# A change to a kernel

A Trainium2 kernel in Tile. Each change is traced through the code before it is run; then its result is given, and at the end why.

## The reference

~~~python
import numpy as np
import jax
import jax.numpy as jnp
def _softmax(x, axis=-1):
    return jax.nn.softmax(x, axis=axis)
def _gelu(x):
    return jax.nn.gelu(x, approximate=True)
def _silu(x):
    return jax.nn.silu(x)
def _sigmoid(x):
    return jax.nn.sigmoid(x)
def _layernorm(x, axis=-1, eps=1e-05):
    m = jnp.mean(x, axis=axis, keepdims=True)
    v = jnp.var(x, axis=axis, keepdims=True)
    return (x - m) / jnp.sqrt(v + eps)
def _scatter_add(tgt, idx, src, axis=0):
    return tgt.at[idx].add(src)
def _segment_sum(src, seg, n):
    return jax.ops.segment_sum(src, seg, n)
kernel_name = 'mk_gnn_ffn_d1_gnn_r8_33d9b1'
def setup_inputs(seed: int=0):
    np.random.seed(seed)
    _w = jnp.asarray
    def _rec_inputs():
        import jax
        import jax.numpy as jnp
        _gk = jax.random.key(seed)
        x = -0.0002117 + 1 * jax.random.normal(jax.random.fold_in(_gk, 1), (6250, 512), jnp.float32)
        _s = jax.random.randint(jax.random.fold_in(_gk, 2), (50000,), 0, 6250, jnp.int32)
        _d = jax.random.randint(jax.random.fold_in(_gk, 3), (50000,), 0, 6250, jnp.int32)
        _loop = jnp.arange(6250, dtype=jnp.int32)
        src = jnp.concatenate([_s, _d, _loop])
        dst = jnp.concatenate([_d, _s, _loop])
        _o = jnp.argsort(dst, stable=True)
        src = src[_o]
        dst = dst[_o]
        return (x, src, dst)
    x, src, dst = _rec_inputs()
    def _L0_gnn_setup():
        import jax, jax.numpy as jnp
        import numpy as np
        N, E, D = (6250, 50000, 512)
        EPS = 1e-05
        key = jax.random.key(seed)
        ks = jax.random.split(key, 5)
        scale = 1.0 / np.sqrt(D)
        x = jax.random.normal(ks[0], (N, D), dtype=jnp.float32)
        edge_index = jax.random.randint(ks[1], (2, E), 0, N, dtype=jnp.int32)
        W_l = jax.random.normal(ks[2], (D, D), dtype=jnp.float32) * scale
        b_l = jnp.zeros((D,), dtype=jnp.float32)
        W_r = jax.random.normal(ks[3], (D, D), dtype=jnp.float32) * scale
        gamma = jnp.ones((D,), dtype=jnp.float32)
        beta = jnp.zeros((D,), dtype=jnp.float32)
        return {'x': x, 'edge_index': edge_index, 'W_l': W_l, 'b_l': b_l, 'W_r': W_r, 'gamma': gamma, 'beta': beta}
    _L0_gnn_all = _L0_gnn_setup()
    _L0_gnn_in = {k: v for k, v in _L0_gnn_all.items() if k in ('W_l', 'b_l', 'W_r', 'gamma', 'beta')}
    del _L0_gnn_all
    def _L0_ffn_setup():
        import jax, jax.numpy as jnp
        import numpy as np
        D, H, E, K = (512, 256, 8, 2)
        EPS = 1e-05
        def _ln(x, g, b):
            m = jnp.mean(x, axis=-1, keepdims=True)
            v = jnp.var(x, axis=-1, keepdims=True)
            return (x - m) * jax.lax.rsqrt(v + EPS) * g + b
        key = jax.random.key(seed)
        ks = jax.random.split(key, 12)
        s = 0.02
        return {'x': jax.random.normal(ks[0], (2, 256, D), jnp.float32), 'Wg1': jax.random.normal(ks[1], (D, 2 * E), jnp.float32) * s, 'bg1': jnp.zeros((2 * E,), jnp.float32), 'Wg2': jax.random.normal(ks[2], (2 * E, E), jnp.float32) * s, 'bg2': jnp.zeros((E,), jnp.float32), 'W1': jax.random.normal(ks[3], (E, D, H), jnp.float32) * s, 'b1': jnp.zeros((E, H), jnp.float32), 'g1': jnp.ones((E, H), jnp.float32), 'be1': jnp.zeros((E, H), jnp.float32), 'W2': jax.random.normal(ks[4], (E, H, H), jnp.float32) * s, 'b2': jnp.zeros((E, H), jnp.float32), 'g2': jnp.ones((E, H), jnp.float32), 'be2': jnp.zeros((E, H), jnp.float32), 'W3': jax.random.normal(ks[5], (E, H, D), jnp.float32) * s, 'b3': jnp.zeros((E, D), jnp.float32)}
    _L0_ffn_all = _L0_ffn_setup()
    _L0_ffn_in = {k: v for k, v in _L0_ffn_all.items() if k in ('Wg1', 'bg1', 'Wg2', 'bg2', 'W1', 'b1', 'g1', 'be1', 'W2', 'b2', 'g2', 'be2', 'W3', 'b3')}
    del _L0_ffn_all
    return {'x': x, 'src': src, 'dst': dst, 'L0_gnn_W_l': _L0_gnn_in['W_l'], 'L0_gnn_b_l': _L0_gnn_in['b_l'], 'L0_gnn_W_r': _L0_gnn_in['W_r'], 'L0_gnn_gamma': _L0_gnn_in['gamma'], 'L0_gnn_beta': _L0_gnn_in['beta'], 'L0_ffn_Wg1': _L0_ffn_in['Wg1'], 'L0_ffn_bg1': _L0_ffn_in['bg1'], 'L0_ffn_Wg2': _L0_ffn_in['Wg2'], 'L0_ffn_bg2': _L0_ffn_in['bg2'], 'L0_ffn_W1': _L0_ffn_in['W1'], 'L0_ffn_b1': _L0_ffn_in['b1'], 'L0_ffn_g1': _L0_ffn_in['g1'], 'L0_ffn_be1': _L0_ffn_in['be1'], 'L0_ffn_W2': _L0_ffn_in['W2'], 'L0_ffn_b2': _L0_ffn_in['b2'], 'L0_ffn_g2': _L0_ffn_in['g2'], 'L0_ffn_be2': _L0_ffn_in['be2'], 'L0_ffn_W3': _L0_ffn_in['W3'], 'L0_ffn_b3': _L0_ffn_in['b3']}
def reference(x, src, dst, L0_gnn_W_l, L0_gnn_b_l, L0_gnn_W_r, L0_gnn_gamma, L0_gnn_beta, L0_ffn_Wg1, L0_ffn_bg1, L0_ffn_Wg2, L0_ffn_bg2, L0_ffn_W1, L0_ffn_b1, L0_ffn_g1, L0_ffn_be1, L0_ffn_W2, L0_ffn_b2, L0_ffn_g2, L0_ffn_be2, L0_ffn_W3, L0_ffn_b3):
    import jax
    import jax.numpy as jnp
    def _L0_gnn_ref(x, edge_index, W_l, b_l, W_r, gamma, beta):
        import jax, jax.numpy as jnp
        import numpy as np
        N, E, D = (6250, 50000, 512)
        EPS = 1e-05
        n = x.shape[0]
        src, dst = (edge_index[0], edge_index[1])
        agg = jax.ops.segment_sum(x[src], dst, num_segments=n)
        cnt = jax.ops.segment_sum(jnp.ones((src.shape[0],), x.dtype), dst, num_segments=n)
        mean_agg = agg / jnp.maximum(cnt, 1.0)[:, None]
        h = mean_agg @ W_l.T + b_l + x @ W_r.T
        mu = jnp.mean(h, axis=0)
        var = jnp.var(h, axis=0)
        h = (h - mu) * jax.lax.rsqrt(var + EPS) * gamma + beta
        return jax.nn.relu(h) + x
    def _L0_ffn_ref(x, Wg1, bg1, Wg2, bg2, W1, b1, g1, be1, W2, b2, g2, be2, W3, b3):
        import jax, jax.numpy as jnp
        import numpy as np
        D, H, E, K = (512, 256, 8, 2)
        EPS = 1e-05
        def _ln(x, g, b):
            m = jnp.mean(x, axis=-1, keepdims=True)
            v = jnp.var(x, axis=-1, keepdims=True)
            return (x - m) * jax.lax.rsqrt(v + EPS) * g + b
        B, S, d = x.shape
        t = x.reshape(-1, d)
        logits = jax.nn.gelu(t @ Wg1 + bg1, approximate=False) @ Wg2 + bg2
        gates_full = jax.nn.softmax(logits, axis=-1)
        topv, topi = jax.lax.top_k(gates_full, K)
        topv = topv / jnp.sum(topv, axis=-1, keepdims=True)
        cw = jnp.sum(jax.nn.one_hot(topi, E, dtype=t.dtype) * topv[..., None], axis=1)
        h = jnp.einsum('td,edh->eth', t, W1) + b1[:, None, :]
        h = jax.nn.gelu(_ln(h, g1[:, None, :], be1[:, None, :]), approximate=False)
        h = jnp.einsum('eth,ehg->etg', h, W2) + b2[:, None, :]
        h = jax.nn.gelu(_ln(h, g2[:, None, :], be2[:, None, :]), approximate=False)
        o = jnp.einsum('eth,eho->eto', h, W3) + b3[:, None, :]
        out = jnp.einsum('te,eto->to', cw, o)
        return out.reshape(B, S, -1)
    edge_index = jnp.stack([src, dst])
    x = x + _L0_gnn_ref(_layernorm(x, axis=-1), edge_index, L0_gnn_W_l, L0_gnn_b_l, L0_gnn_W_r, L0_gnn_gamma, L0_gnn_beta)
    x = x + _L0_ffn_ref(_layernorm(x, axis=-1)[None], L0_ffn_Wg1, L0_ffn_bg1, L0_ffn_Wg2, L0_ffn_bg2, L0_ffn_W1, L0_ffn_b1, L0_ffn_g1, L0_ffn_be1, L0_ffn_W2, L0_ffn_b2, L0_ffn_g2, L0_ffn_be2, L0_ffn_W3, L0_ffn_b3)[0]
    return x
_drawn_inputs = setup_inputs
def setup_inputs(seed=0):
    import zlib
    import numpy as np
    out = dict(_drawn_inputs(seed))
    spreads = {'L0_gnn_b_l': (0.0, 0.8),
     'L0_gnn_gamma': (1.0, 0.2),
     'L0_gnn_beta': (0.0, 0.1),
     'L0_ffn_bg1': (0.0, 0.28),
     'L0_ffn_bg2': (0.0, 0.1),
     'L0_ffn_b1': (0.0, 0.545),
     'L0_ffn_g1': (1.0, 0.6),
     'L0_ffn_be1': (0.0, 0.8),
     'L0_ffn_b2': (0.0, 0.1),
     'L0_ffn_g2': (1.0, 0.6),
     'L0_ffn_be2': (0.0, 0.8),
     'L0_ffn_b3': (0.0, 0.1)}
    factors = {}
    for name, (base, spread) in spreads.items():
        noise = np.random.default_rng([zlib.crc32(name.encode()), seed]).standard_normal(out[name].shape)
        drawn = base * np.exp(spread * noise) if base else spread * noise
        out[name] = jnp.asarray(drawn.astype(out[name].dtype))
    for name, factor in factors.items():
        out[name] = (out[name] * factor).astype(out[name].dtype)
    return out
~~~

## The kernel

This version passes the check below. Parts that the changes do not touch are left out, as marked.

~~~python
from contextlib import ExitStack
import concourse.bass as bass
import concourse.tile as tile
from concourse import mybir
from concourse.bass import ds
from concourse.masks import make_identity
from concourse._compat import with_exitstack
F32 = mybir.dt.float32
I32 = mybir.dt.int32
AF = mybir.ActivationFunctionType
OP = mybir.AluOpType
AX = mybir.AxisListType
PSUM = bass.MemoryType.PSUM
DRAM = bass.MemoryType.DRAM
P = 128
EPS = 1e-5
OOB = 65536.0
def bcast_rows(ap, n):
    return bass.AP(tensor=ap.tensor, offset=ap.offset, ap=[[0, P], [1, n]])
@with_exitstack
def gnn_moe_kernel(ctx: ExitStack, tc: tile.TileContext, x, src, dst, wlT, b_l, wrT, gamma, beta,
                   wg1, bg1, wg2, bg2, w1, b1, g1T, be1T, w2, b2, g2T, be2T, w3, b3, out):
    nc = tc.nc
    N, D = x.shape
    NE = src.shape[0]
    E, _, H = w1.shape
    GH = wg1.shape[1]
    KD = D // P
    KH = H // P
    NT = -(-N // P)
    NP = NT * P
    NC = -(-NE // P)
    NB = -(-NC // P)
    HEAD = NP
    TRASH = HEAD + NB * P
    ROWS = TRASH + P
    W = D + 1
    assert D == 512 and H == 256 and N < OOB and ROWS < OOB
    def rows(t):
        return min(P, N - t * P)
    const = ctx.enter_context(tc.tile_pool(name="const", bufs=1))
    dram = ctx.enter_context(tc.tile_pool(name="dram", bufs=1, space=DRAM))
    y_d = dram.tile([NP, D], F32, name="y_d")
    agg_d = dram.tile([ROWS, W], F32, name="agg_d")
    d_d = dram.tile([NP, D], F32, name="d_d")
    ident = const.tile([P, P], F32, name="ident")
    make_identity(nc, ident)
    ones = const.tile([P, P], F32, name="ones")
    nc.vector.memset(ones, 1.0)
    mhalf = const.tile([P, E], F32, name="mhalf")
    nc.vector.memset(mhalf, -0.5)
    mr = const.tile([P, NT, 2], F32, name="mr")
    bn_a = const.tile([P, D], F32, name="bn_a")
    bn_b = const.tile([P, D], F32, name="bn_b")
    w1s = const.tile([P, KD, E, H], F32, name="w1s")
    def layernorm_stats(pool, src_tile, mv):
        st = pool.tile([P, 6], F32, name="st")
        nc.vector.bn_stats(st, src_tile)
        nc.vector.bn_aggr(mv, st)
        nc.vector.tensor_scalar(mv[:, 1:2], mv[:, 1:2], EPS, None, op0=OP.add)
        nc.gpsimd.tensor_tensor(mv[:, 1:2], mv[:, 1:2], mhalf[:, 0:1], op=OP.pow)
    with ExitStack() as gnn:
        big = gnn.enter_context(tc.tile_pool(name="big", bufs=1))
        edge = gnn.enter_context(tc.tile_pool(name="edge", bufs=1))
        first = ExitStack()
        prep = first.enter_context(tc.tile_pool(name="prep", bufs=1))
        work = first.enter_context(tc.tile_pool(name="rows", bufs=2))
        ps = gnn.enter_context(tc.tile_pool(name="ps", bufs=2, space=PSUM))
        wl = prep.tile([P, KD, D], F32, name="wl")
        wr = big.tile([P, KD, D], F32, name="wr")
        blb = big.tile([P, D], F32, name="blb")
        nc.sync.dma_start(wl, wlT.rearrange("(k p) o -> p k o", p=P))
        zero = prep.tile([P, W], F32, name="zero")
        nc.vector.memset(zero, 0.0)
        agg_v = agg_d.rearrange("(n p) c -> p n c", p=P)
        xn_T = []
        for t in range(NT):
            r = rows(t)
            xt = work.tile([P, D], F32, name="xt", bufs=4)
            if r < P:
                nc.vector.memset(xt, 0.0)
            nc.sync.dma_start(xt[:r], x[t * P:t * P + r, :])
            if t == 2:
                nc.sync.dma_start(wr, wrT.rearrange("(k p) o -> p k o", p=P))
                nc.sync.dma_start(blb, bcast_rows(b_l, D))
            layernorm_stats(work, xt, mr[:, t, :])
            nc.vector.tensor_scalar(xt, xt, mr[:, t, 0:1], mr[:, t, 1:2], op0=OP.subtract, op1=OP.mult)
            pt = ps.tile([P, KD, P], F32, name="pt")
            for k in range(KD):
                nc.tensor.transpose(pt[:, k, :], xt[:, k * P:(k + 1) * P], ident)
            xT = big.tile([P, KD, P], F32, name=f"xT{t}")
            xn_T.append(xT)
            nc.scalar.copy(xT, pt)
            py = ps.tile([P, D], F32, name="py")
            for k in range(KD):
                nc.tensor.matmul(py, xT[:, k, :], wl[:, k, :], start=(k == 0), stop=(k == KD - 1))
            yt = work.tile([P, D], F32, name="yt", bufs=3)
            nc.vector.tensor_copy(yt, py)
            nc.sync.dma_start(y_d[t * P:(t + 1) * P, :], yt)
        dst_i = prep.tile([P, NB, P], I32, name="dst_i")
        src_i = prep.tile([P, NB, P], I32, name="src_i")
        last_i = prep.tile([P, NB], I32, name="last_i")
        nc.vector.memset(dst_i, int(OOB))
        nc.vector.memset(src_i, 0)
        nc.vector.memset(last_i, -1)
        nfull, tail = NE // P, NE % P
        for tl, v in ((dst_i, dst), (src_i, src)):
            g0 = nfull // P
            nc.sync.dma_start(tl[:, :g0, :], v[:g0 * P * P].rearrange("(g p e) -> p g e", p=P, e=P))
            if nfull > g0 * P:
                nc.sync.dma_start(tl[:nfull - g0 * P, g0, :],
                                  v[g0 * P * P:nfull * P].rearrange("(p e) -> p e", e=P))
            if tail:
                q = nfull - g0 * P
                nc.sync.dma_start(tl[q:q + 1, g0, :tail],
                                  v[nfull * P:].rearrange("(p e) -> p e", p=1))
        with nc.allow_non_contiguous_dma(reason="one element of each chunk"):
            for g in range(NB):
                lo = 1 if g == 0 else 0
                hi = min(P, NC - g * P)
                nc.sync.dma_start(last_i[lo:hi, g:g + 1],
                                  bass.AP(tensor=dst.tensor, offset=dst.offset + (g * P + lo) * P - 1,
                                          ap=[[P, hi - lo], [1, 1]]))
        for n0 in range(0, ROWS // P, 19):
            n1 = min(ROWS // P, n0 + 19)
            nc.sync.dma_start(agg_v[:, n0:n1, :], zero[:, None, :].to_broadcast([P, n1 - n0, W]))
        for k in range(KD):
            nc.sync.dma_start(w1s[:, k], w1[:, k * P:(k + 1) * P, :].rearrange("e p h -> p e h"))
        dst_f = prep.tile([P, NB, P], F32, name="dst_f")
        idx_f = prep.tile([P, NB, P], F32, name="idx_f")
        last_f = prep.tile([P, NB], F32, name="last_f")
        nc.vector.tensor_copy(dst_f, dst_i)
        nc.vector.tensor_copy(last_f, last_i)
        desc = prep.tile([P, NB + 1], F32, name="desc")
        ug = prep.tile([P, P], F32, name="ug")
        for g in range(NB):
            nc.vector.tensor_tensor(ug[:, 1:], dst_f[:, g, :P - 1], dst_f[:, g, 1:], op=OP.is_gt)
            nc.vector.tensor_tensor(ug[:, 0:1], last_f[:, g:g + 1], dst_f[:, g, 0:1], op=OP.is_gt)
            nc.vector.tensor_reduce(desc[:, g:g + 1], ug, AX.X, OP.add)
        nc.vector.tensor_reduce(desc[:, NB:], desc[:, :NB], AX.X, OP.add)
        pu = ps.tile([P, 1], F32, name="pt")
        nc.tensor.matmul(pu, ones, desc[:, NB:], start=True, stop=True)
        bad = edge.tile([P, 2], F32, name="bad")
        bad_i = edge.tile([P, 1], I32, name="bad_i")
        nc.vector.tensor_scalar(bad[:, 0:1], pu, 0.5, None, op0=OP.is_gt)
        nc.vector.tensor_scalar(bad[:, 1:2], bad[:, 0:1], OOB, None, op0=OP.mult)
        nc.vector.tensor_copy(bad_i, bad[:, 0:1])
        eq = prep.tile([P, P], F32, name="eq")
        hd = prep.tile([P, 2], F32, name="hd")
        chunk_i = prep.tile([P, NB], I32, name="chunk_i")
        nc.gpsimd.iota(chunk_i, pattern=[[P, NB]], base=HEAD, channel_multiplier=1)
        chunk_f = prep.tile([P, NB], F32, name="chunk_f")
        nc.vector.tensor_copy(chunk_f, chunk_i)
        for g in range(NB):
            nc.vector.tensor_tensor(eq[:, 1:], dst_f[:, g, 1:], dst_f[:, g, :P - 1], op=OP.is_equal)
            nc.vector.tensor_tensor(eq[:, 0:1], dst_f[:, g, 0:1], last_f[:, g:g + 1], op=OP.is_equal)
            nc.vector.scalar_tensor_tensor(idx_f[:, g, 1:], eq[:, 1:], OOB, dst_f[:, g, 1:],
                                           op0=OP.mult, op1=OP.add)
# ... lines 159 to 161 left out
            nc.vector.tensor_scalar(idx_f[:, g, :], idx_f[:, g, :], bad[:, 1:2], None, op0=OP.add)
# ... lines 163 to 165 left out
        scol = edge.tile([P, NB * P], I32, name="scol")
        icol = edge.tile([P, NB * P], I32, name="icol")
        for g in range(NB):
            for a, b in ((src_f, scol), (dst_f, dcol), (idx_f, icol)):
                pc = ps.tile([P, P], F32, name="pt")
                nc.tensor.transpose(pc, a[:, g, :], ident)
                nc.vector.tensor_copy(b[:, g * P:(g + 1) * P], pc)
# ... lines 173 to 176 left out
        work = second.enter_context(tc.tile_pool(name="chunks", bufs=2))
        def z_unit(t):
            pz = ps.tile([P, D], F32, name="py")
            for k in range(KD):
                nc.tensor.matmul(pz, xn_T[t][:, k, :], wr[:, k, :], start=(k == 0), stop=(k == KD - 1))
            nc.vector.tensor_add(xn_T[t].rearrange("p k q -> p (k q)"), pz, blb)
        def same(col):
            p = ps.tile([P, P], F32, name="pt")
            nc.tensor.transpose(p, col.to_broadcast([P, P]), ident)
            return p
        nz = 0
        for c in range(NC):
            xg = work.tile([P, D], F32, name="xg", bufs=6)
            nc.gpsimd.indirect_dma_start(
                out=xg, out_offset=None, in_=y_d[:, :],
                in_offset=bass.IndirectOffsetOnAxis(ap=scol[:, c:c + 1], axis=0))
            pd = same(dcol[:, c:c + 1])
            res = work.tile([P, W], F32, name="res", bufs=4)
            m = work.tile([P, P], F32, name="m", bufs=3)
            nc.vector.tensor_scalar(m, pd, dcol[:, c:c + 1], None, op0=OP.is_equal, op1=OP.add,
                                    accum_out=res[:, D:])
            pa = ps.tile([P, D], F32, name="pa")
            nc.tensor.matmul(pa, m, xg, start=True, stop=True)
            nc.scalar.copy(res[:, :D], pa)
            st = nc.gpsimd.indirect_dma_start(
                out=agg_d[:, :], out_offset=bass.IndirectOffsetOnAxis(ap=icol[:, c:c + 1], axis=0),
                in_=res, in_offset=None, bounds_check=ROWS - 1, oob_is_err=False)
            tc.declare_no_dep(st.ins, group="runs", reason="every row is written by one chunk")
            tc.add_to_no_dep_group("runs", st.ins)
            if (c + 1) * NT >= (nz + 1) * NC and nz < NT:
                z_unit(nz)
                nz += 1
        jrow = edge.tile([P, P], I32, name="jrow")
        nc.gpsimd.iota(jrow, pattern=[[1, P]], base=0, channel_multiplier=-1)
        before = edge.tile([P, P], F32, name="before")
        nc.vector.tensor_copy(before, jrow)
        nc.vector.tensor_scalar(before, before, 0.0, None, op0=OP.is_lt)
        trash_i = edge.tile([P, 1], I32, name="trash_i")
        nc.gpsimd.iota(trash_i, pattern=[[0, 1]], base=TRASH, channel_multiplier=1)
        trash = edge.tile([P, 1], F32, name="trash")
        nc.vector.tensor_copy(trash, trash_i)
        def merged(dcolumn, rows_in, width, cnt_out, pd, pa):
            m = work.tile([P, P], F32, name="m", bufs=3)
            nc.vector.tensor_scalar(m, pd, dcolumn, None, op0=OP.is_equal, op1=OP.add,
# ... lines 221 to 223 left out
            nc.vector.scalar_tensor_tensor(mb, m, 1.0, before, op0=OP.mult, op1=OP.mult,
# ... lines 225 to 227 left out
        for g in range(NB):
# ... lines 229 to 232 left out
            ixi = work.tile([P, 2], I32, name="ixi")
            nc.vector.tensor_scalar(ix[:, 0:1], dc, float(N), None, op0=OP.min)
            pd = same(dc)
            pa = ps.tile([P, D], F32, name="pa")
            junk = work.tile([P, 1], F32, name="junk")
            m, earlier = merged(dc, hrow, W, junk, pd, pa)
            pcnt = ps.tile([P, 1], F32, name="pt")
            nc.tensor.matmul(pcnt, m, hrow[:, D:], start=True, stop=True)
            nc.vector.scalar_tensor_tensor(ix[:, 1:2], earlier[:, 0:1], OOB, dc, op0=OP.mult, op1=OP.add)
            nc.vector.tensor_copy(ixi, ix)
            old = work.tile([P, W], F32, name="old")
            nc.gpsimd.indirect_dma_start(
                out=old, out_offset=None, in_=agg_d[:, :],
                in_offset=bass.IndirectOffsetOnAxis(ap=ixi[:, 0:1], axis=0))
            nc.vector.tensor_add(old[:, :D], old[:, :D], pa)
            nc.vector.tensor_add(old[:, D:], old[:, D:], pcnt)
            nc.gpsimd.indirect_dma_start(
                out=agg_d[:, :], out_offset=bass.IndirectOffsetOnAxis(ap=ixi[:, 1:2], axis=0),
                in_=old, in_offset=None, bounds_check=ROWS - 1, oob_is_err=False)
        flag = nc.values_load(bad_i[0:1, 0:1], skip_runtime_bounds_check_because="it is 0 or 1")
        with tc.If(flag > 0):
            with tc.For_i(0, NC, 1) as i:
                dc = work.tile([P, 1], F32, name="fdc", bufs=1)
                sc = work.tile([P, 1], I32, name="fsc", bufs=1)
                nc.vector.tensor_copy(dc, dcol[:, ds(i, 1)])
                nc.vector.tensor_copy(sc, scol[:, ds(i, 1)])
                xg = work.tile([P, D], F32, name="xg", bufs=6)
                nc.gpsimd.indirect_dma_start(
                    out=xg, out_offset=None, in_=y_d[:, :],
                    in_offset=bass.IndirectOffsetOnAxis(ap=sc[:, 0:1], axis=0))
                pd = same(dc)
                res = work.tile([P, W], F32, name="res", bufs=4)
                pa = ps.tile([P, D], F32, name="pa")
                _, earlier = merged(dc, xg, D, res[:, D:], pd, pa)
                nc.scalar.copy(res[:, :D], pa)
                fx = work.tile([P, 3], F32, name="fx", bufs=1)
                fi = work.tile([P, 1], I32, name="fi", bufs=1)
                nc.vector.tensor_scalar(fx[:, 0:1], earlier[:, 0:1], 0.5, None, op0=OP.is_gt)
                nc.vector.tensor_scalar(fx[:, 1:2], dc, OOB, None, op0=OP.is_ge)
# ... lines 272 to 275 left out
                nc.gpsimd.indirect_dma_start(
                    out=agg_d[:, :], out_offset=bass.IndirectOffsetOnAxis(ap=fi[:, 0:1], axis=0),
                    in_=res, in_offset=None, compute_op=OP.add)
        second.close()
        work = gnn.enter_context(tc.tile_pool(name="nodes", bufs=2))
        shift = work.tile([P, D], F32, name="shift", bufs=1)
        p1 = ps.tile([P, D], F32, name="p1", bufs=1)
        p2 = ps.tile([P, D], F32, name="p2", bufs=1)
        for t in range(NT):
            r = rows(t)
            at = work.tile([P, W], F32, name="at", bufs=3)
            nc.sync.dma_start(at, agg_d[t * P:(t + 1) * P, :])
            rc = work.tile([P, 2], F32, name="rc")
            nc.vector.tensor_scalar(rc[:, 0:1], at[:, D:], 1.0, None, op0=OP.max)
            nc.vector.reciprocal(rc[:, 1:2], rc[:, 0:1])
            nc.vector.scalar_tensor_tensor(at[:, :D], at[:, :D], rc[:, 1:2],
                                           xn_T[t].rearrange("p k q -> p (k q)"),
                                           op0=OP.mult, op1=OP.add)
            if t == 0:
                pm = ps.tile([P, D], F32, name="py")
                nc.tensor.matmul(pm, ones, at[:, :D], start=True, stop=True)
                nc.scalar.mul(shift, pm, 1.0 / P)
            dt = work.tile([P, D], F32, name="dt", bufs=3)
            nc.vector.tensor_sub(dt, at[:, :D], shift)
            sq = work.tile([P, D], F32, name="sq")
            nc.scalar.activation(sq, dt, AF.Square)
            nc.tensor.matmul(p1, ones[:r], dt[:r], start=(t == 0), stop=(t == NT - 1))
            nc.tensor.matmul(p2, ones[:r], sq[:r], start=(t == 0), stop=(t == NT - 1))
            nc.sync.dma_start(d_d[t * P:(t + 1) * P, :], dt)
        gb = work.tile([P, 2, D], F32, name="gb", bufs=1)
        nc.sync.dma_start(gb[:, 0, :], bcast_rows(gamma, D))
        nc.sync.dma_start(gb[:, 1, :], bcast_rows(beta, D))
        mean = work.tile([P, D], F32, name="mean", bufs=1)
        var = work.tile([P, D], F32, name="var", bufs=1)
        nc.scalar.mul(mean, p1, 1.0 / N)
        nc.scalar.mul(var, p2, 1.0 / N)
        nc.vector.tensor_mul(bn_a, mean, mean)
        nc.vector.tensor_sub(var, var, bn_a)
        nc.vector.tensor_scalar(var, var, 0.0, EPS, op0=OP.max, op1=OP.add)
        nc.gpsimd.tensor_tensor(var, var, mhalf[:, 0:1].to_broadcast([P, D]), op=OP.pow)
# ... lines 316 to 322 stand in the diff
    wg1s = wts.tile([P, KD, GH], F32, name="wg1s")
    nc.sync.dma_start(wg1s, wg1.rearrange("(k p) g -> p k g", p=P))
    bg1s = wts.tile([GH, 1], F32, name="bg1s")
    nc.sync.dma_start(bg1s, bg1.rearrange("(p o) -> p o", o=1))
# ... lines 327 to 360 stand in the diff
        if r < P:
            nc.vector.memset(xt, 0.0)
# ... lines 363 to 512 stand in the diff
    from concourse.bass_utils import run_bass_kernel_spmd as run
    a = {k: np.asarray(v) for k, v in inputs.items()}
    E, H = a["L0_ffn_g1"].shape
    def columns(v):
        return v.reshape(E * H // P, P).T
    g, f = "L0_gnn_", "L0_ffn_"
    args = {
        "x": a["x"], "src": a["src"], "dst": a["dst"],
        "wlT": a[g + "W_l"].T, "b_l": a[g + "b_l"], "wrT": a[g + "W_r"].T,
        "gamma": a[g + "gamma"], "beta": a[g + "beta"],
        "wg1": a[f + "Wg1"], "bg1": a[f + "bg1"], "wg2": a[f + "Wg2"], "bg2": a[f + "bg2"],
        "w1": a[f + "W1"], "b1": a[f + "b1"].reshape(-1),
        "g1T": columns(a[f + "g1"]), "be1T": columns(a[f + "be1"]),
        "w2": a[f + "W2"], "b2": a[f + "b2"].reshape(-1),
        "g2T": columns(a[f + "g2"]), "be2T": columns(a[f + "be2"]),
        "w3": a[f + "W3"], "b3": a[f + "b3"],
    }
    nc = bacc.Bacc("TRN2", target_bir_lowering=False, num_devices=1)
    arrays, aps = {}, []
    for name, v in args.items():
        v = np.ascontiguousarray(v)
        arrays[f"in_{name}"] = v
        aps.append(nc.dram_tensor(f"in_{name}", v.shape, mybir.dt.from_np(v.dtype), kind="ExternalInput").ap())
    aps.append(nc.dram_tensor("out_0", a["x"].shape, F32, kind="ExternalOutput").ap())
# ... lines 537 to 540 left out
~~~

## The check

Each version is built for the chip and then run in the instruction-level simulator with its race detector on. The run must end, and the outputs must be finite and agree with the reference within bounds. A version can fail by a data race, a semaphore race, a deadlock, NaN or inf, wrong values, a read of memory that it has not written, or a refusal by the build. The simulator fills memory that was never written with NaN and refuses most reads of bytes that still belong to an earlier tile. Tile gives a tile its slot at its first write; tiles of one tag take their slots in the order in which the code first writes them, while other ready work may be reordered; a deadlock over slots is found when the kernel is built.

## Change 1, to the kernel above

~~~diff
--- before.py
+++ after.py
@@ -316,7 +316,15 @@
         nc.vector.tensor_mul(bn_a, var, gb[:, 0, :])
         nc.vector.tensor_mul(mean, mean, bn_a)
         nc.vector.tensor_sub(bn_b, gb[:, 1, :], mean)
-    GT = 4
+    NG = 3
+    ends = [-(-NT * q // NG) for q in range(NG + 1)]
+    groups = [list(range(ends[q], ends[q + 1])) for q in range(NG)]
+    GMAX = max(len(g) for g in groups)
+    slots = [(2 * P * len(g) + E * (P - 1)) // P for g in groups]
+    SMAX = max(slots)
+    xs_d = [dram.tile([n * P, D], F32, name=f"xs_d{q}") for q, n in enumerate(slots)]
+    os_d = [dram.tile([n * P, D], F32, name=f"os_d{q}") for q, n in enumerate(slots)]
+    x1_d = dram.tile([NP, D], F32, name="x1_d")
     wts = ctx.enter_context(tc.tile_pool(name="wts", bufs=1))
     sb = ctx.enter_context(tc.tile_pool(name="sb", bufs=2))
     ps = ctx.enter_context(tc.tile_pool(name="ps2", bufs=2, space=PSUM))
@@ -327,34 +335,52 @@
     wg2s = wts.tile([GH + 1, E], F32, name="wg2s")
     nc.sync.dma_start(wg2s[:GH], wg2)
     nc.sync.dma_start(wg2s[GH:], bg2.rearrange("(o p) -> o p", o=1))
-    b1s = wts.tile([P, E * H], F32, name="b1s")
-    nc.sync.dma_start(b1s, bcast_rows(b1, E * H))
-    gbe = wts.tile([P, 4, E * KH], F32, name="gbe")
+    gbe = wts.tile([P, E, 4, KH], F32, name="gbe")
     for j, a in enumerate((g1T, be1T, g2T, be2T)):
-        nc.sync.dma_start(gbe[:, j, :], a)
+        nc.sync.dma_start(gbe[:, :, j, :], a.rearrange("p (e k) -> p e k", k=KH))
+    b1s = wts.tile([P, E, H], F32, name="b1s")
+    nc.sync.dma_start(b1s.rearrange("p e h -> p (e h)"), bcast_rows(b1, E * H))
     w2s = wts.tile([P, KH, E, H], F32, name="w2s")
     for k in range(KH):
         nc.sync.dma_start(w2s[:, k], w2[:, k * P:(k + 1) * P, :].rearrange("e p h -> p e h"))
-    b2s = wts.tile([P, E * H], F32, name="b2s")
-    nc.sync.dma_start(b2s, bcast_rows(b2, E * H))
+    b2s = wts.tile([P, E, H], F32, name="b2s")
+    nc.sync.dma_start(b2s.rearrange("p e h -> p (e h)"), bcast_rows(b2, E * H))
     w3s = wts.tile([P, KH, E, D], F32, name="w3s")
     for k in range(KH):
         nc.sync.dma_start(w3s[:, k], w3[:, k * P:(k + 1) * P, :].rearrange("e p o -> p e o"))
-    b3s = wts.tile([E, D], F32, name="b3s")
-    nc.sync.dma_start(b3s, b3)
+    b3s = wts.tile([P, E, D], F32, name="b3s")
+    nc.sync.dma_start(b3s.rearrange("p e o -> p (e o)"),
+                      bcast_rows(b3.rearrange("e o -> (e o)"), E * D))
     order_i = wts.tile([P, E], I32, name="order_i")
     nc.gpsimd.iota(order_i, pattern=[[-1, E]], base=E, channel_multiplier=0)
     order = wts.tile([P, E], F32, name="order")
     nc.vector.tensor_copy(order, order_i)
+    low_i = wts.tile([P, P], I32, name="low_i")
+    nc.gpsimd.iota(low_i, pattern=[[1, P]], base=0, channel_multiplier=-1)
+    lower = wts.tile([P, P], F32, name="lower")
+    nc.vector.tensor_copy(lower, low_i)
+    nc.vector.tensor_scalar(lower, lower, 0.0, None, op0=OP.is_gt)
+    slot_i = wts.tile([P, SMAX], I32, name="slot_i")
+    nc.gpsimd.iota(slot_i, pattern=[[1, SMAX]], base=0, channel_multiplier=0)
+    slot_f = wts.tile([P, SMAX], F32, name="slot_f")
+    nc.vector.tensor_copy(slot_f, slot_i)
+    seg = wts.tile([P, E, GMAX], F32, name="seg")
+    nc.vector.memset(seg, 1.0)
+    nc.vector.memset(seg[:, :, 0:1], 0.0)
+    one8 = wts.tile([P, E], F32, name="one8")
+    nc.vector.memset(one8, 1.0)
+    mr2 = wts.tile([P, NT, 2], F32, name="mr2")
+    nc.vector.tensor_scalar(mr2[:, :, 0], mr[:, :, 1], 1.0, None, op0=OP.add)
+    nc.vector.scalar_tensor_tensor(mr2[:, :, 1], mr[:, :, 0], -1.0, mr[:, :, 1], op0=OP.mult, op1=OP.mult)
     gts = []
     for i in range(2):
-        g = wts.tile([GH + 1, GT * P], F32, name=f"gts{i}")
+        g = wts.tile([GH + 1, P], F32, name=f"gts{i}")
         nc.vector.memset(g, 1.0)
         gts.append(g)
-    groups = [list(range(t, min(NT, t + GT))) for t in range(0, NT, GT)]
-    X1, TT, CW, CWT, HN, HT = {}, {}, {}, {}, {}, {}
-    def stage_in(t):
-        q, j = divmod(t, GT)
+    t2 = wts.tile([P, GMAX, D], F32, name="t2")
+    POS, CW, EXP, PL = {}, {}, {}, {}
+    def stage_in(q, j):
+        t = groups[q][j]
         r = rows(t)
         xt = sb.tile([P, D], F32, name="xt")
         dt = sb.tile([P, D], F32, name="dt")
@@ -363,150 +389,216 @@
         nc.sync.dma_start(xt[:r], x[t * P:t * P + r, :])
         nc.sync.dma_start(dt, d_d[t * P:(t + 1) * P, :])
         nc.gpsimd.tensor_mul(dt, dt, bn_a)
-        nc.gpsimd.tensor_add(dt, dt, bn_b)
-        x1 = sb.tile([P, D], F32, name="x1", bufs=2 * GT)
-        X1[t] = x1
-        nc.vector.tensor_scalar(x1, xt, mr[:, t, 0:1], mr[:, t, 1:2], op0=OP.subtract, op1=OP.mult)
-        nc.vector.scalar_tensor_tensor(x1, dt, 0.0, x1, op0=OP.max, op1=OP.add)
-        nc.vector.tensor_add(x1, x1, xt)
-        mv = sb.tile([P, 2], F32, name="mv")
-        layernorm_stats(sb, x1, mv)
-        nc.vector.tensor_scalar(xt, x1, mv[:, 0:1], mv[:, 1:2], op0=OP.subtract, op1=OP.mult)
+        nc.scalar.activation(xt, xt, AF.Identity, bias=mr2[:, t, 1:2], scale=mr2[:, t, 0:1])
+        nc.vector.tensor_add(dt, dt, bn_b)
+        x1 = sb.tile([P, D], F32, name="x1")
+        nc.vector.scalar_tensor_tensor(x1, dt, 0.0, xt, op0=OP.max, op1=OP.add)
+        nc.sync.dma_start(x1_d[t * P:(t + 1) * P, :], x1)
+        mv = sb.tile([P, 3], F32, name="mv")
+        layernorm_stats(sb, x1, mv[:, 0:2])
+        nc.vector.scalar_tensor_tensor(mv[:, 2:3], mv[:, 0:1], -1.0, mv[:, 1:2], op0=OP.mult, op1=OP.mult)
+        nc.scalar.activation(t2[:, j, :], x1, AF.Identity, bias=mv[:, 2:3], scale=mv[:, 1:2])
         pt = ps.tile([P, KD, P], F32, name="pt")
         for k in range(KD):
-            nc.tensor.transpose(pt[:, k, :], xt[:, k * P:(k + 1) * P], ident)
+            nc.tensor.transpose(pt[:, k, :], t2[:, j, k * P:(k + 1) * P], ident)
+        tt = sb.tile([P, KD, P], F32, name="tt")
+        nc.scalar.copy(tt, pt)
+        pg = ps.tile([GH, P], F32, name="pg", bufs=1)
+        for k in range(KD):
+            nc.tensor.matmul(pg, wg1s[:, k, :], tt[:, k, :], start=(k == 0), stop=(k == KD - 1))
+        g = gts[j % 2]
+        nc.scalar.activation(g[:GH], pg, AF.Gelu, bias=bg1s)
         if j == 0:
-            TT[q] = sb.tile([P, KD, GT * P], F32, name="tt")
-        nc.scalar.copy(TT[q][:, :, j * P:(j + 1) * P], pt)
-    def stage_gate(q):
+            PL[q] = ps.tile([P, GMAX, E], F32, name="pl", bufs=1)
+        nc.tensor.matmul(PL[q][:, j, :], g, wg2s, start=True, stop=True)
+    def stage_route(q):
         n = len(groups[q])
-        pg = ps.tile([GH, GT * P], F32, name="pg", bufs=1)
-        for k in range(KD):
-            nc.tensor.matmul(pg[:, :n * P], wg1s[:, k, :], TT[q][:, k, :n * P],
-                             start=(k == 0), stop=(k == KD - 1))
-        g = gts[q % 2]
-        nc.scalar.activation(g[:GH, :n * P], pg[:, :n * P], AF.Gelu, bias=bg1s)
-        pl = ps.tile([P, GT, E], F32, name="pg", bufs=1)
-        for j in range(n):
-            nc.tensor.matmul(pl[:, j, :], g[:, j * P:(j + 1) * P], wg2s, start=True, stop=True)
-        a = sb.tile([P, GT, E], F32, name="ga")
-        o = sb.tile([P, GT, E], F32, name="go")
-        k = sb.tile([P, GT, E], F32, name="gk")
-        cw = sb.tile([P, GT, E], F32, name="cw")
-        s = sb.tile([P, 4, GT], F32, name="gs")
+        ns = slots[q]
+        pl = PL[q]
+        def small(name, bufs=1):
+            return sb.tile([P, GMAX, E], F32, name=name, bufs=bufs)[:, :n]
+        a, o, m1, m2 = small("ga"), small("go"), small("gm1"), small("gm2")
+        s = sb.tile([P, 4, GMAX], F32, name="gs", bufs=1)
+        cw = wts.tile([P, 2, GMAX], F32, name=f"cw{q}")
         CW[q] = cw
-        a, o, k, cw = a[:, :n], o[:, :n], k[:, :n], cw[:, :n]
         def wide(v):
-            return s[:, v, :n, None].to_broadcast([P, n, E])
+            return v[:, :n, None].to_broadcast([P, n, E])
         ordb = order[:, None, :].to_broadcast([P, n, E])
         nc.vector.tensor_reduce(s[:, 0, :n], pl[:, :n], AX.X, OP.max)
-        nc.vector.tensor_tensor(a, pl[:, :n], wide(0), op=OP.subtract)
+        nc.vector.tensor_tensor(a, pl[:, :n], wide(s[:, 0]), op=OP.subtract)
         nc.scalar.activation(a, a, AF.Exp)
         nc.vector.tensor_reduce(s[:, 0, :n], a, AX.X, OP.add)
         nc.vector.reciprocal(s[:, 1, :n], s[:, 0, :n])
-        nc.vector.tensor_tensor(a, a, wide(1), op=OP.mult)
-        for i in range(2):
+        nc.vector.tensor_tensor(a, a, wide(s[:, 1]), op=OP.mult)
+        for i, m in enumerate((m1, m2)):
             nc.vector.tensor_reduce(s[:, i, :n], a, AX.X, OP.max)
-            nc.vector.tensor_tensor(o, a, wide(i), op=OP.is_equal)
+            nc.vector.tensor_tensor(o, a, wide(s[:, i]), op=OP.is_equal)
             nc.vector.tensor_tensor(o, o, ordb, op=OP.mult)
             nc.vector.tensor_reduce(s[:, 2, :n], o, AX.X, OP.max)
-            nc.vector.tensor_tensor(o, o, wide(2), op=OP.is_equal)
+            nc.vector.tensor_tensor(m, o, wide(s[:, 2]), op=OP.is_equal)
             if i == 0:
-                nc.vector.tensor_tensor(cw, o, wide(0), op=OP.mult)
-                nc.vector.scalar_tensor_tensor(a, o, -2.0, a, op0=OP.mult, op1=OP.add)
-            else:
-                nc.vector.tensor_tensor(k, o, wide(1), op=OP.mult)
-                nc.vector.tensor_add(cw, cw, k)
+                nc.vector.scalar_tensor_tensor(a, m, -2.0, a, op0=OP.mult, op1=OP.add)
         nc.vector.tensor_add(s[:, 2, :n], s[:, 0, :n], s[:, 1, :n])
         nc.vector.reciprocal(s[:, 3, :n], s[:, 2, :n])
-        nc.vector.tensor_tensor(cw, cw, wide(3), op=OP.mult)
-        ct = sb.tile([E, GT * P], F32, name="cwt")
-        CWT[q] = ct
-        pc = ps.tile([E, GT * P], F32, name="pg", bufs=1)
+        for i in range(2):
+            nc.vector.tensor_mul(cw[:, i, :n], s[:, i, :n], s[:, 3, :n])
+        if rows(groups[q][-1]) < P:
+            r = rows(groups[q][-1])
+            nc.vector.tensor_scalar(m1[:, n - 1, :], m1[:, n - 1, :], isrow[:, 0:1], None, op0=OP.mult)
+            nc.vector.tensor_scalar(m2[:, n - 1, :], m2[:, n - 1, :], isrow[:, 0:1], None, op0=OP.mult)
+        m = small("gm")
+        nc.vector.tensor_add(m, m1, m2)
+        pr = ps.tile([P, GMAX, E], F32, name="pm")
+        nc.tensor.matmul(pr[:, :n], lower, m, start=True, stop=True)
+        pc = ps.tile([P, GMAX, E], F32, name="pm")
+        nc.tensor.matmul(pc[:, :n], ones, m, start=True, stop=True)
+        tot = sb.tile([P, E, GMAX], F32, name="tot", bufs=1)
+        inc = sb.tile([P, E, GMAX], F32, name="inc", bufs=1)
+        if n < GMAX:
+            nc.vector.memset(tot, 0.0)
+        nc.vector.tensor_copy(tot[:, :, :n], pc[:, :n].rearrange("p t e -> p e t"))
+        nc.vector.tensor_tensor_scan(inc.rearrange("p e t -> p (e t)"), seg.rearrange("p e t -> p (e t)"),
+                                     tot.rearrange("p e t -> p (e t)"), 0.0, op0=OP.mult, op1=OP.add)
+        te = sb.tile([P, 3, E], F32, name="te", bufs=1)
+        te_i = sb.tile([P, E], I32, name="te_i", bufs=1)
+        nc.vector.tensor_scalar(te_i, inc[:, :, GMAX - 1], float(P - 1), None, op0=OP.add)
+        nc.vector.tensor_scalar(te_i, te_i, 7, None, op0=OP.arith_shift_right)
+        nc.vector.tensor_copy(te[:, 0], te_i)
+        nc.vector.tensor_tensor_scan(te[:, 1], one8, te[:, 0], 0.0, op0=OP.mult, op1=OP.add)
+        nc.vector.tensor_sub(te[:, 2], te[:, 1], te[:, 0])
+        ef = sb.tile([P, SMAX, E - 1], F32, name="ef", bufs=1)
+        nc.vector.tensor_tensor(ef[:, :ns], te[:, 1, None, :E - 1].to_broadcast([P, ns, E - 1]),
+                                slot_f[:, :ns, None].to_broadcast([P, ns, E - 1]), op=OP.is_le)
+        er = sb.tile([P, SMAX], F32, name="er", bufs=1)
+        nc.vector.tensor_reduce(er[:, :ns], ef[:, :ns], AX.X, OP.add)
+        ei = wts.tile([P, SMAX], I32, name=f"ei{q}")
+        nc.vector.tensor_copy(ei[:, :ns], er[:, :ns])
+        EXP[q] = ei
+        nc.vector.tensor_sub(inc, inc, tot)
+        nc.vector.scalar_tensor_tensor(inc, te[:, 2, :, None].to_broadcast([P, E, GMAX]), float(P), inc,
+                                       op0=OP.mult, op1=OP.add)
+        nc.vector.tensor_add(o, pr[:, :n], inc[:, :, :n].rearrange("p e t -> p t e"))
+        pos = wts.tile([P, 2, GMAX], I32, name=f"pos{q}")
+        pf = sb.tile([P, 2, GMAX], F32, name="pf", bufs=1)
+        for i, mm in enumerate((m1, m2)):
+            nc.vector.tensor_mul(a, o, mm)
+            nc.vector.tensor_reduce(pf[:, i, :n], a, AX.X, OP.add)
+        if rows(groups[q][-1]) < P:
+            nc.vector.tensor_scalar(pf[:, :, n - 1], pf[:, :, n - 1], isrow[:, 1:2], None, op0=OP.add)
+        nc.vector.tensor_copy(pos[:, :, :n], pf[:, :, :n])
+        POS[q] = pos
         for j in range(n):
-            nc.tensor.transpose(pc[:, j * P:(j + 1) * P], cw[:, j, :], ident)
-        nc.scalar.copy(ct[:, :n * P], pc[:, :n * P])
-    def normed(t, layer, product, bias):
-        hn = sb.tile([P, E, H], F32, name="hn", bufs=3)
-        HN[t, layer] = hn
-        st = sb.tile([P, E, 6], F32, name="hst")
-        mv = sb.tile([P, E, 2], F32, name="hmv")
-        for e in range(0, E, 2):
-            pm = ps.tile([P, 2, H], F32, name="pm", bufs=3)
-            product(pm, e)
-            nc.vector.tensor_add(hn[:, e:e + 2, :].rearrange("p a h -> p (a h)"),
-                                 pm.rearrange("p a h -> p (a h)"), bias[:, e * H:(e + 2) * H])
-            for f in (e, e + 1):
-                nc.vector.bn_stats(st[:, f, :], hn[:, f, :])
-                nc.vector.bn_aggr(mv[:, f, :], st[:, f, :])
-        rs = sb.tile([P, E], F32, name="hrs")
-        nc.vector.tensor_scalar(rs, mv[:, :, 1], EPS, None, op0=OP.add)
-        nc.gpsimd.tensor_tensor(rs, rs, mhalf, op=OP.pow)
-        for e in range(E):
-            nc.vector.tensor_scalar(hn[:, e, :], hn[:, e, :], mv[:, e, 0:1], rs[:, e:e + 1],
-                                    op0=OP.subtract, op1=OP.mult)
-    def activated(t, layer):
-        hn = HN.pop((t, layer))
-        hT = sb.tile([P, E * KH, P], F32, name="hT")
-        HT[t, layer] = hT
-        flat = hn.rearrange("p e h -> p (e h)")
-        for e0 in range(0, E * KH, 4):
-            pt = ps.tile([P, 4, P], F32, name="pt")
-            for i in range(4):
-                f = e0 + i
-                nc.tensor.transpose(pt[:, i, :], flat[:, f * P:(f + 1) * P], ident)
-            for i in range(4):
-                f = e0 + i
-                nc.scalar.activation(hT[:, f, :], pt[:, i, :], AF.Gelu,
-                                     bias=gbe[:, 2 * layer + 1, f:f + 1],
-                                     scale=gbe[:, 2 * layer, f:f + 1])
-    def stage_1(t):
-        q, j = divmod(t, GT)
-        def product(pm, e):
-            for k in range(KD):
-                nc.tensor.matmul(pm, TT[q][:, k, j * P:(j + 1) * P], w1s[:, k, e:e + 2, :],
-                                 start=(k == 0), stop=(k == KD - 1))
-        normed(t, 0, product, b1s)
-    def stage_2(t):
-        activated(t, 0)
-        hT = HT.pop((t, 0))
-        def product(pm, e):
-            for f in range(2):
-                for k in range(KH):
-                    nc.tensor.matmul(pm[:, f, :], hT[:, (e + f) * KH + k, :], w2s[:, k, e + f, :],
-                                     start=(k == 0), stop=(k == KH - 1))
-        normed(t, 1, product, b2s)
-    def stage_3(t):
-        q, j = divmod(t, GT)
-        activated(t, 1)
-        hT = HT.pop((t, 1))
-        acc = X1.pop(t)
+            for i in range(2):
+                st = nc.gpsimd.indirect_dma_start(
+                    out=xs_d[q][:, :], out_offset=bass.IndirectOffsetOnAxis(ap=pos[:, i, j:j + 1], axis=0),
+                    in_=t2[:, j, :], in_offset=None, bounds_check=ns * P - 1, oob_is_err=False)
+                tc.declare_no_dep(st.ins, group=f"rows{q}", reason="every row is written once")
+                tc.add_to_no_dep_group(f"rows{q}", st.ins)
+    EV, XT, HN = {}, {}, {}
+    def normed(i, layer, pm, bias):
+        hn = sb.tile([P, H], F32, name=f"hn{layer}")
+        nc.vector.tensor_add(hn, pm, bias)
+        st = sb.tile([P, 6], F32, name=f"hst{layer}")
+        mv = sb.tile([P, 3], F32, name=f"hmv{layer}")
+        nc.vector.bn_stats(st, hn)
+        nc.vector.bn_aggr(mv[:, 0:2], st)
+        nc.vector.tensor_scalar(mv[:, 1:2], mv[:, 1:2], EPS, None, op0=OP.add)
+        nc.gpsimd.tensor_tensor(mv[:, 1:2], mv[:, 1:2], mhalf[:, 0:1], op=OP.pow)
+        nc.vector.scalar_tensor_tensor(mv[:, 2:3], mv[:, 0:1], -1.0, mv[:, 1:2], op0=OP.mult, op1=OP.mult)
+        nc.scalar.activation(hn, hn, AF.Identity, bias=mv[:, 2:3], scale=mv[:, 1:2])
+        HN[i, layer] = hn
+    def activated(i, layer):
+        hn = HN.pop((i, layer))
+        gb = EV[i][1]
+        hT = sb.tile([P, KH, P], F32, name=f"hT{layer}")
+        pt = ps.tile([P, KD, P], F32, name="pt")
+        for k in range(KH):
+            nc.tensor.transpose(pt[:, k, :], hn[:, k * P:(k + 1) * P], ident)
+        for k in range(KH):
+            nc.scalar.activation(hT[:, k, :], pt[:, k, :], AF.Gelu,
+                                 bias=gb[:, 2 * layer + 1, k:k + 1], scale=gb[:, 2 * layer, k:k + 1])
+        return hT
+    def stage_1(q, s):
+        xe = sb.tile([P, D], F32, name="xe")
+        nc.sync.dma_start(xe, xs_d[q][s * P:(s + 1) * P, :])
+        e = nc.values_load(EXP[q][0:1, s:s + 1], engines=[mybir.EngineType.PE, mybir.EngineType.DVE],
+                           min_val=0, max_val=E - 1,
+                           skip_runtime_bounds_check_because="a count of at most E - 1 comparisons")
+        gb = sb.tile([P, 4, KH], F32, name="gb", bufs=4)
+        nc.vector.tensor_copy(gb, gbe[:, ds(e, 1)].rearrange("p o j k -> p (o j) k"))
+        EV[q, s] = (e, gb)
+        pt = ps.tile([P, KD, P], F32, name="pt")
+        for k in range(KD):
+            nc.tensor.transpose(pt[:, k, :], xe[:, k * P:(k + 1) * P], ident)
+        xT = sb.tile([P, KD, P], F32, name="xT")
+        nc.scalar.copy(xT, pt)
+        pm = ps.tile([P, H], F32, name="pm")
+        for k in range(KD):
+            nc.tensor.matmul(pm, xT[:, k, :], w1s[:, k, ds(e, 1), :].rearrange("p o h -> p (o h)"),
+                             start=(k == 0), stop=(k == KD - 1))
+        normed((q, s), 0, pm, b1s[:, ds(e, 1), :].rearrange("p o h -> p (o h)"))
+    def stage_2(q, s):
+        hT = activated((q, s), 0)
+        e = EV[q, s][0]
+        pm = ps.tile([P, H], F32, name="pm")
+        for k in range(KH):
+            nc.tensor.matmul(pm, hT[:, k, :], w2s[:, k, ds(e, 1), :].rearrange("p o h -> p (o h)"),
+                             start=(k == 0), stop=(k == KH - 1))
+        normed((q, s), 1, pm, b2s[:, ds(e, 1), :].rearrange("p o h -> p (o h)"))
+    def stage_3(q, s):
+        hT = activated((q, s), 1)
+        e = EV.pop((q, s))[0]
         po = ps.tile([P, D], F32, name="po")
-        nc.tensor.matmul(po, CWT[q][:, j * P:(j + 1) * P], b3s, start=True, stop=True)
-        nc.vector.tensor_add(acc, acc, po)
-        for e in range(E):
-            po = ps.tile([P, D], F32, name="po")
-            for k in range(KH):
-                nc.tensor.matmul(po, hT[:, e * KH + k, :], w3s[:, k, e, :],
-                                 start=(k == 0), stop=(k == KH - 1))
-            nc.vector.scalar_tensor_tensor(acc, po, CW[q][:, j, e:e + 1], acc, op0=OP.mult, op1=OP.add)
+        for k in range(KH):
+            nc.tensor.matmul(po, hT[:, k, :], w3s[:, k, ds(e, 1), :].rearrange("p o h -> p (o h)"),
+                             start=(k == 0), stop=(k == KH - 1))
+        oe = sb.tile([P, D], F32, name="oe")
+        nc.vector.tensor_add(oe, po, b3s[:, ds(e, 1), :].rearrange("p o h -> p (o h)"))
+        nc.sync.dma_start(os_d[q][s * P:(s + 1) * P, :], oe)
+    def combine(q, j):
+        t = groups[q][j]
         r = rows(t)
+        acc = sb.tile([P, D], F32, name="xt")
+        nc.sync.dma_start(acc, x1_d[t * P:(t + 1) * P, :])
+        for i in range(2):
+            ov = sb.tile([P, D], F32, name="dt")
+            nc.gpsimd.indirect_dma_start(
+                out=ov[:r], out_offset=None, in_=os_d[q][:, :],
+                in_offset=bass.IndirectOffsetOnAxis(ap=POS[q][:r, i, j:j + 1], axis=0))
+            nc.vector.scalar_tensor_tensor(acc[:r], ov[:r], CW[q][:r, i, j:j + 1], acc[:r],
+                                           op0=OP.mult, op1=OP.add)
         nc.sync.dma_start(out[t * P:t * P + r, :], acc[:r])
-    def fill(q):
-        if q < len(groups):
-            for t in groups[q]:
-                stage_in(t)
-            stage_gate(q)
-    fill(0)
-    for t in range(NT + 2):
-        if t < NT:
-            stage_1(t)
-        if 0 <= t - 1 < NT:
-            stage_2(t - 1)
-        if 0 <= t - 2 < NT:
-            stage_3(t - 2)
-        if t % GT == 1 and t < NT:
-            fill(t // GT + 1)
+    isrow = wts.tile([P, 2], F32, name="isrow")
+    row_i = wts.tile([P, 1], I32, name="row_i")
+    nc.gpsimd.iota(row_i, pattern=[[0, 1]], base=0, channel_multiplier=1)
+    nc.vector.tensor_copy(isrow[:, 0:1], row_i)
+    nc.vector.tensor_scalar(isrow[:, 0:1], isrow[:, 0:1], float(rows(NT - 1)), None, op0=OP.is_lt)
+    nc.vector.tensor_scalar(isrow[:, 1:2], isrow[:, 0:1], -OOB, OOB, op0=OP.mult, op1=OP.add)
+    def experts(q, others):
+        n = slots[q]
+        done = 0
+        for s in range(n + 2):
+            if s < n:
+                stage_1(q, s)
+            if 0 <= s - 1 < n:
+                stage_2(q, s - 1)
+            if 0 <= s - 2 < n:
+                stage_3(q, s - 2)
+            while done < len(others) and done * n < (s + 1) * len(others):
+                others[done]()
+                done += 1
+    for q in range(NG + 1):
+        before_q = [lambda j=j: combine(q - 2, j) for j in range(len(groups[q - 2]))] if q > 1 else []
+        after_q = []
+        if q < NG:
+            after_q = [lambda j=j: stage_in(q, j) for j in range(len(groups[q]))] + [lambda: stage_route(q)]
+        if q == 0:
+            for f in after_q:
+                f()
+        else:
+            experts(q - 1, after_q + before_q)
+    for j in range(len(groups[-1])):
+        combine(NG - 1, j)
 def kernel(**inputs):
     import numpy as np
     import concourse.bacc as bacc
~~~

### Trace

1. The hunks in order.
 - Hunk 1 replaces `GT` with three groups and adds DRAM tiles `xs_d{q}`, `os_d{q}` and `x1_d`.
 - Hunk 2 reshapes `gbe`, `b1s`, `b2s` and `b3s`. It adds `lower`, `slot_f`, `seg`, `one8`, `mr2` and `t2`, and shrinks `gts`.
 - Hunk 3 rewrites `stage_in` and adds `stage_route`, which scatters token rows to `xs_d[q]` by expert. Expert stages then work on 128-row slots with a runtime expert index, and `combine` gathers two result rows per token. PSUM tags are pt, pg, pl, pm and po.

2. Group sizes. N = 6250 gives NT = 49, with 106 rows in the last tile. `ends` is 0, 17, 33, 49, so the groups hold 17, 16 and 16 tiles and GMAX = 17. `slots` is (4352+1016)//128 = 41, then (4096+1016)//128 = 39 twice. The sum of ceil(c_e/128) is at most (total + 8·127)/128, so the slots always suffice.

3. PSUM: pt 2, pg 1, pl 1, pm 2, po 2 make 8 banks. `pl` is 17·8·4 = 544 bytes, inside one bank. Each gate matmul uses start=True in that bank. The Trainium skill's PSUM page says that this clears bits and not data, so earlier columns of `PL[q]` keep their values. This closes.

4. SBUF bytes per partition.
 - const: about 38,336, of which `w1s` is 32,768.
 - wts: `w2s` 16,384, `w3s` 32,768, `b1s` and `b2s` 8,192 each, `b3s` 16,384, `t2` 34,816 and about 5,700 of small tiles, in all about 122,400.
 - sb: nine 4,096-byte shares (xt, dt, x1, tt, xe, xT, hn0+hn1, hT0+hT1, oe) and about 6,240 small, in all about 43,100.
 - The total is near 203,900 of about 212,800, so about 9 KB remain. It fits.

5. Slot lifetimes. `hn0` of slot s is written in `stage_1(s)` and read in `stage_2(s)` one trip later, after `stage_1(s+1)` writes its own: two live, two buffers. `gb` lives through three trips and has `bufs=4`. `PL[q]` is released by `stage_route(q)` before `stage_in(q+1, 0)`. In `combine`, tags "xt" and "dt" are used and dropped in one call. No cycle over slots is seen.

6. Late binding: could the lambdas see a wrong q? They bind `j=j` and read q within the same trip of `for q in range(NG + 1)`, so q is current. `isrow` is assigned before that loop, hence before `stage_route(2)`. In `experts`, at s = n+1 the condition `done * n < (s + 1) * len(others)` holds for every done below len, so all units run.

7. Routing values. `lower` is 1 where column exceeds row, so `pr` counts earlier tokens of the tile. `pc` holds tile totals. `seg` is 0 at t = 0, so the scan restarts for each expert. With n = 16 `tot` is zeroed first, so column 16 of `inc` carries the full count. `te[:, 0]` is (count+127)>>7, `te[:, 1]` the running slot count and `te[:, 2]` its exclusive form. The position is 128·te2 plus the exclusive tile prefix plus `pr`: unique for each (token, expert). The 22 pad rows of tile 48 get 65536, above `bounds_check=ns * P - 1`, and are skipped.

8. Operands. `pr` and `pc` are read one per VectorE instruction, with the other input in SBUF. GpSimd gets SBUF operands only. The runtime index is loaded for PE and DVE, the two engines that use `ds(e, 1)`. `ei` has `ns` written columns and s stays below `ns`; the value lies in 0 to 7.

9. Order through DRAM. The scatters of a group are declared independent of each other only, and they write distinct rows. Reads of `xs_d[q]`, and gathers of `os_d[q]` after its stores, remain ordinary tile dependencies. `t2` is rewritten by `stage_in(q+1, j)` after the scatters that read it, also a tracked dependency. No unordered pair is found.

10. Who writes `xs_d[q]` before it is read? The only writer is the scatter with `out=xs_d[q][:, :]`, two rows for each real token. Group 0 writes 2·17·128 = 4352 rows, while the tile has 41·128 = 5248. So 896 rows are never written. Groups 1 and 2 have 4992 rows each; they receive 4096 and 2·(15·128+106) = 4052, leaving 896 and 940. No memset or zeroing DMA to `xs_d` is printed, and the `zero` tile of the first phase went only to `agg_d`.

11. Are those rows read? `nc.sync.dma_start(xe, xs_d[q][s * P:(s + 1) * P, :])` reads whole slots for s = 0 to 40. The 41 slots cover all 5248 rows, so all 896 unwritten rows are loaded, whatever the routing. Part lie at the ends of experts' last slots; any slots beyond `te[:, 1]` are unwritten throughout, and their index is 7.

12. What follows? Never-written memory holds NaN, so the load of `xe` reads NaN rows. `nc.tensor.transpose(pt[:, k, :], xe[...], ident)` takes the tile with an identity. The Trainium skill's TensorE page describes it as `out = in.T @ identity`; were it plain products, NaN times 0 would spread to the real tokens in that slot. Even if the transpose only moves data, NaN columns would, if nothing stops the run, reach `xT`, then `pm`, `hn0`, the statistics, Gelu, `oe` and `os_d`.

13. Could padding be harmless? With a moving transpose each row stays separate, and `combine` gathers only positions that were written. The final output might then be finite. But the rows that the slot loads read are still NaN, in every group and on every schedule, and no line masks them.

14. Remaining reads: `x1_d` is written whole by `stage_in` before `combine`; `ov[:r]` is gathered before use; `te`, `pf` and `cw` are read only where written. `d_d` covers all 6272 rows. These are clean.

15. Forecast. The build looks sound in space and slots, and ordering appears tracked. The certain fault is the slot load of `xs_d` rows that nothing writes. That load is itself a read of unwritten memory; since the simulator supplies NaN there, it should show as NaN on the way, from the first partly filled slot of group 0.

Verdict before the run: it produces NaN or inf (chance of passing: 6 in 100).

### Result

The version produced NaN or inf.

~~~text
NonfiniteError: xs_d0_15098 has 59392 nan elements, 90.625%
~~~

## Trying a fix

Steps 10 and 11 found it. `xs_d0` is the name of `xs_d[0]`; 59392 NaN at 90.625% implies 65536 elements, one 128-by-512 load by `stage_1`, with 116 rows unwritten and 12 scattered. All three tiles need full initial writes; `os_d` and `x1_d` already get them.

~~~diff
--- before.py
+++ after.py
@@ -370,4 +370,11 @@
     one8 = wts.tile([P, E], F32, name="one8")
     nc.vector.memset(one8, 1.0)
+    zero = wts.tile([P, D], F32, name="zero")
+    nc.vector.memset(zero, 0.0)
+    for q in range(NG):
+        xs_v = xs_d[q].rearrange("(n p) c -> p n c", p=P)
+        for n0 in range(0, slots[q], 19):
+            n1 = min(slots[q], n0 + 19)
+            nc.sync.dma_start(xs_v[:, n0:n1, :], zero[:, None, :].to_broadcast([P, n1 - n0, D]))
     mr2 = wts.tile([P, NT, 2], F32, name="mr2")
     nc.vector.tensor_scalar(mr2[:, :, 0], mr[:, :, 1], 1.0, None, op0=OP.add)
~~~

Zeros reach every row of the three `xs_d` tiles before the scatters, which are exempt only from one another, as with `agg_d`. Padding rows then stay finite: zero input gives `b1s` and a positive variance. The new tile takes 2048 of about 9000 spare bytes. The remaining risk is a later fault in `stage_2`, `stage_3` or `combine` that the NaN stop hid. Chance of passing: 86 in 100.

The patched version passed the check.

The run confirms that filling `xs_d` removes the NaN and that no second fault was behind it in this check; the patched version was not run on a chip. The patch cures the fault: padding rows become zeros. It adds no order beyond its own writes, which the scatters must follow, and it writes 4352 of group 0's 5248 rows twice.

## Why change 1 failed

The rule comes from the check's text: memory that was never written holds NaN, and reading it can be a failure; the load of these `xs_d` rows is one even where `combine` would never gather the resulting rows. Before the change the expert stages took whole token tiles from `TT[q]` in SBUF, and `nc.vector.memset(xt, 0.0)` filled the short last tile, so no padding row was left unwritten.

Harm on a chip is unsettled. The later matmuls keep token rows apart, but whether a NaN row spreads in the transpose is not settled by the run.

The trace in hindsight. The forecast was right, and the patched version bears out its cause. Step 10 decided it, with 896 unwritten rows in groups 0 and 1 and 940 in group 2; recounting 5248 − 4352, 4992 − 4096 and 4992 − 4052 agrees. Step 11 added that every slot is loaded. Step 12 rested on a conditional guess about NaN in the transpose, and step 13 left the final output open. The failing run stopped at `xs_d0`, before those questions mattered, and the passing run, with no NaN left in the padding, does not answer them.

To carry over. When a change scatters rows into a buffer rounded up to whole blocks and then loads whole blocks, compare rows written with rows read, and find the line that fills the padding.
